# A change to a kernel

A Trainium2 kernel in Tile. Each change is traced through the code before it is run; then its result is given, and at the end why.

## The inputs

From the reference program:

~~~python
kernel_name = 'mk_pixart_seq_d1_seqx_r4_5fe24f'
~~~

The reference program's inputs, by name, type and shape:

~~~text
x: float32 [16, 256, 256]
cond_1024: float32 [16, 256]
ctx_1024: float32 [16, 256, 256]
L0_xcond_W_mod: float32 [256, 1536]
L0_xcond_b_mod: float32 [1536]
L0_xcond_W_qkv: float32 [256, 768]
L0_xcond_b_qkv: float32 [768]
L0_xcond_W_proj: float32 [256, 256]
L0_xcond_b_proj: float32 [256]
L0_xcond_W_qc: float32 [256, 256]
L0_xcond_b_qc: float32 [256]
L0_xcond_W_kvc: float32 [256, 512]
L0_xcond_b_kvc: float32 [512]
L0_xcond_W_cproj: float32 [256, 256]
L0_xcond_b_cproj: float32 [256]
L0_xcond_W_mlp1: float32 [256, 1024]
L0_xcond_b_mlp1: float32 [1024]
L0_xcond_W_mlp2: float32 [1024, 256]
L0_xcond_b_mlp2: float32 [256]
~~~

## The kernel

This version passes the check below. Parts that the changes do not touch are left out, as marked.

~~~python
from collections import defaultdict
from itertools import chain
from contextlib import ExitStack
import concourse.bass as bass
import concourse.tile as tile
from concourse import mybir
from concourse.masks import make_identity
from concourse._compat import with_exitstack
F32 = mybir.dt.float32
F32R = mybir.dt.float32r
AF = mybir.ActivationFunctionType
ALU = mybir.AluOpType
AX = mybir.AxisListType
P = 128
EPS = 1e-6
@with_exitstack
def pixart_block(
    ctx: ExitStack,
    tc: tile.TileContext,
    x, cond, ctxt,
    W_mod, b_mod, W_qkv, W_proj, b_proj, W_qc, W_kvc,
    W_cproj, b_cproj, W_mlp1, W_mlp2, b_mlp2, bias_rows,
    out,
):
    nc = tc.nc
    B, N, H = x.shape
    NH = 16
    HD = H // NH
    SCALE = HD ** -0.5
    NT = N // P
    KC = H // P
    MLP = W_mlp1.shape[1]
    NF = MLP // P
    class InOrder:
        def __init__(self, eng, on):
            self.eng, self.on = eng, on
        def __getattr__(self, op):
            f = getattr(self.eng, op)
            def issue(*a, **k):
                i = f(*a, **k)
                return tc.keep_in_program_order(i) if self.on else i
            return issue
    E_ = {'M': ((-17, -12, -10, -1, 1), (0, 3, 4, 7, 9), (8, 11, 13, 15)), 'CUT': 8, 'LN': {'s': 'pool', 'c': 'pool', 'q': 'pool'}, 'ON': (1, 1, 1), 'L0': -16, 'L1': 1, 'S0': -7, 'A0': 0, 'T0': 1, 'H': (7, 11, 14, 15), 'S1': 5, 'A1': 7, 'L2': 9, 'T1': 9, 'S2': 32, 'AP': 23, 'DV': (0, 1), 'HP': (1, 0), 'BZ': {}, 'AV': {1: [(1, 2), (1, 3)], 9: [(0, 0), (0, 1)]}, 'AHEAD': (0, 0, 0, 0, 0, 2), 'W1P': [(-9, 1), (-8, 1), (-7, 1), (-6, 1), (-5, 1), (-5, 5), (-4, 3), (-3, 1), (-3, 3), (-3, 5), (-3, 7), (-2, 1), (-2, 2), (-2, 5)], 'W2P': [(-4, 7), (-3, 0), (-3, 4), (-3, 6), (-3, 7), (-2, 2), (-2, 4), (-2, 6), (-1, 0), (-1, 1)], 'XP': 1, 'IL': 1, 'MF': 0, 'SH': 4, 'RAMP': 1, 'HA': 1, 'MP': 16, 'W': (7, 1, 0, 0), 'PRE': 'z0qp z0kp load rest ld2 one0 silu b12 brow L0a turn L0b b4 L0d scale T0t sc1 hik lok L1a T0h L1b T0l b4 shift hiq K0a L1d bk loq K0m K0h K0x0 K0x1 K0y0p K0y1p T1t K0l T1h K0l0 K0l1 bq T1l Q0a Q0m Q0h Q0x0 Q0y0p Q0x1 Q0y1p Q0l Q0l0 Q0l1 z1kp z1qp K1a K1b hiv lov Q1a Q1b K1x0 K1x1 K1y0 K1y1 K1l K1l0 K1l1 Q1x0 Q1x1 Q1y0 Q1y1 Q1l Q1l0 Q1l1 L2a L2b L2c V0a V0b bv b9 ld3', 'SL': {(-1, 0): 'V1a', (-1, 1): 'T2t T2h T2p vone z2kp z2qp', (-1, 2): 'V1b', (-1, 3): 'rest', (-1,4): 'M0 rest one1 ld4', (-1, 5): 'K2a L3a', (-1, 6): 'K2m L3b L3p L3c', (-1, 7): 'd3 one2 rest', (0, 0): 'd6 rest', (0, 1): 'rest', (0, 2): 'd3', (0, 4): 'rest', (1, 0): 'rest', (1, 5): 'rest', (1, 7): 'rest'}}
    PE = InOrder(nc.tensor, True)
    ACT, DVE, POOL, SP = (InOrder(e, True) for e in (nc.scalar, nc.vector, nc.gpsimd, nc.sync))
    const = ctx.enter_context(tc.tile_pool(name="const", bufs=1))
    work = ctx.enter_context(tc.tile_pool(name="work", bufs=2))
    dram = ctx.enter_context(tc.tile_pool(name="dram", bufs=2, space=bass.MemoryType.DRAM))
    psum = ctx.enter_context(tc.tile_pool(name="psum", bufs=2, space=bass.MemoryType.PSUM))
    LONG, SHORT = "gen", "tr"
    ps_turn = [0]
    def ps_gen(name, tag=None):
        if tag is None and ps_turn[0] is not None:
            ps_turn[0] ^= 1
            tag = (SHORT, LONG)[ps_turn[0]]
        tag = tag or SHORT
        return psum.tile([P, 512], F32, tag=tag, name=name, bufs=2)
    wz = const.tile([P, P], F32, name="wz")
    DVE.memset(wz, 0.0)
    ident = const.tile([P, P], F32, name="ident")
    make_identity(nc, ident)
    mhalf = const.tile([P, 2], F32, name="mhalf")
    POOL.memset(mhalf, -0.5)
    big = [const.tile([P, 2, 8, N], F32R, name=f"big{i}") for i in range(3)]
    vts = [const.tile([P, NT, NH, 32], F32, name=f"v{i}") for i in range(3)]
    mxs = [const.tile([P, 160], F32, name=f"mx{i}") for i in range(3)]
    for t_ in mxs:
        POOL.memset(t_, 0.0)
    wself = const.tile([P, 16, H], F32R, name="wself")
    ones = const.tile([8, N], F32, name="ones")
    DVE.memset(ones, 1.0)
    BMOD, BQKV, BQC, BKVC, BM1 = 0, 12, 18, 20, 24
    ct_ = work.tile([B, 2, H], F32, tag="qkh", name="c_sb", bufs=3)
    c_sb, th = ct_[:, 0], ct_[:, 1]
    SP.dma_start(c_sb, cond)
    X = {}
    def tok(ap, b):
        return ap[b].rearrange("(t p) h -> p t h", p=P)
    def load_x(b):
        X[b] = work.tile([P, NT, H], F32, tag="x", name=f"x_{b}", bufs=5)
        SP.dma_start(X[b], tok(x, b))
    brow = const.tile([32, P], F32, name="brow")
    def stage(w_ap, c0, name, tag="pt", bufs=5, t=None, q=SP):
        if t is None:
            t = work.tile([P, KC, H], F32, tag=tag, name=name, bufs=bufs)
        q.dma_start(t, w_ap[:, c0:c0 + H].rearrange("(k p) c -> p k c", p=P))
        return t
    def split(hi, lo, src, eng=POOL, hp=0):
        (DVE, POOL, ACT)[E_['HP'][hp]].tensor_copy(hi, src) if E_['HP'][hp] < 2 else ACT.copy(hi, src)
        eng.tensor_tensor(lo, src, hi, ALU.subtract)
    def wtile(name, c):
        return [const.tile([P, KC, c], F32R, name=f"{name}{s}") for s in ("h", "l")]
# ... lines 93 to 95 left out
    cpT = const.tile([P, 12, B], F32, name="cpT")
    bqkv = const.tile([P, 6, B], F32, name="bqkv")
    sc1 = const.tile([P, 2, 2, B], F32, name="sc1")
    bT = const.tile([P, 32], F32, name="bT")
    sT = const.tile([P, KC, B], F32, name="sT")
    cb = const.tile([P, H], F32, name="cb")
    gd = dram.tile([B, 4, H], F32, name="gd", bufs=1)
    cd = dram.tile([1, H], F32, name="cd", bufs=1)
    st = psum.tile([P, 2, 512], F32, tag="st", name="st", bufs=1)
    sp = [psum.tile([P, 512], F32, tag=f"s{r}", name=f"s{r}", bufs=1) for r in range(2)]
    spots = []
    def cols(dst, src, rhs, bias, name):
        pst = st[:, len(spots) % 2, 2 * B * len(spots):]
        spots.append(name)
        n = 0
        for w in src:
            for t in range(w.shape[2] // P):
                for k in range(KC):
                    PE.matmul(pst[:, n * B:(n + 1) * B], w[:, k, t * P:(t + 1) * P], rhs[:, k],
                              start=(k == 0), stop=(k == KC - 1))
                n += 1
        DVE.tensor_tensor(dst, pst[:, :n * B].rearrange("p (n b) -> p n b", b=B),
                          bias.unsqueeze(2).to_broadcast([P, n, B]), ALU.add)
    def cols_wide(dst, w, lhs, bias, name):
        row = work.tile([B, H], F32, tag="xg", name=f"row_{name}")
        pst = ps_gen(f"ps_{name}")
        for k in range(KC):
            PE.matmul(pst[:B, :H], lhs[:, k], w[:, k], start=(k == 0), stop=(k == KC - 1))
        ACT.copy(row, pst[:B, :H])
        yield
        pst = ps_gen(f"psc_{name}")
        for n in range(KC):
            PE.transpose(pst[:, n * B:(n + 1) * B], row[:, n * P:(n + 1) * P], ident[:B, :B])
        DVE.tensor_tensor(dst, pst[:, :KC * B].rearrange("p (n b) -> p n b", b=B),
                          bias.unsqueeze(2).to_broadcast([P, KC, B]), ALU.add)
    def busy(n, where):
        for _ in range(n):
            PE.matmul(where[:, :P], wz, wz, start=True, stop=True)
    ts = [work.tile([P, 2, KC, H], F32, tag="pt", name=f"wf{i}", bufs=5) for i in range(3)]
    wm0, wm1, wk, wq, wv = (ts[i // 2][:, i % 2] for i in range(5))
    dummy = const.tile([P, 2], F32, name="dummy")
    def f_load():
        X[0] = work.tile([P, NT, H], F32, tag="x", name="x_0", bufs=5)
        ACT.dma_start(X[0], tok(x, 0))
        stage(W_mod, H, "", t=wm1)
        SP.dma_start(brow, bias_rows)
        stage(W_qkv, H, "", t=wk)
        stage(W_mod, 0, "", t=wm0)
        stage(W_qkv, 0, "", t=wq)
        load_x(1)
        stage(W_qkv, 2 * H, "", t=wv)
    def f_silu():
        ACT.activation(dummy, mhalf, AF.Tanh)
        ACT.activation(th, c_sb, AF.Tanh, scale=0.5)
        DVE.scalar_tensor_tensor(th, th, 1.0, c_sb, ALU.add, ALU.mult)
    def f_turn():
        pst = st[:, 1, 480:]
        for k in range(KC):
            PE.transpose(pst[:, k * B:(k + 1) * B], th[:, k * P:(k + 1) * P], ident[:B, :B])
        ACT.mul(sT.rearrange("p k b -> p (k b)"), pst[:, :KC * B], 0.5)
    def f_brow():
        pst = sp[1][:, :32]
        PE.transpose(pst[:, :32], brow, ident[:32, :32])
        ACT.copy(bT, pst[:, :32])
    def f_scale():
        cols(cpT[:, 2:4], [wm1], sT, bT[:, BMOD + 2:BMOD + 4], "scale")
    def f_sc1():
        DVE.tensor_scalar(sc1[:, 0], cpT[:, 2:4], 1.0, None, ALU.add)
    def f_shift():
        cols(cpT[:, 0:2], [wm0], sT, bT[:, BMOD:BMOD + 2], "shift")
    def f_b(i):
        w = (wq, wk, wv)[i]
        cols(bqkv[:, 2 * i:2 * i + 2], [w], cpT, bT[:, BQKV + 2 * i:BQKV + 2 * i + 2], "b" + "qkv"[i])
    def f_hi(i):
        ACT.copy((Wq, Wk, Wv)[i][0], (wq, wk, wv)[i])
    def f_lo(i):
        w = (Wq, Wk, Wv)[i]
        (POOL if i < 2 else DVE).tensor_tensor(w[1], (wq, wk, wv)[i], w[0], ALU.subtract)
    def setup_rest():
        gb = work.tile([B, 2, 2, H], F32, tag="pt", name="gb", bufs=5)
        gA, bb = gb[:, 0], gb[:, 1]
        bc = const.tile([1, H], F32, name="bc")
# ... lines 178 to 183 left out
        pst = ps_gen("ps_ga")
# ... lines 185 to 188 left out
        pst = ps_gen("ps_pb")
# ... lines 190 to 195 left out
        pst = ps_gen("ps_cb")
# ... lines 197 to 216 left out
    def layernorm(src, name):
        o = Box()
        def stats():
            o.st = work.tile([P, NT, 6], F32, tag="bnst", name=f"st_{name}")
            for t in range(NT):
                DVE.bn_stats(o.st[:, t], src()[:, t])
        def rstd(power=True):
            o.mv = work.tile([P, NT, 2], F32, tag="bnmv", name=f"mv_{name}")
            for t in range(NT):
                DVE.bn_aggr(o.mv[:, t], o.st[:, t])
            o.rs = work.tile([P, NT], F32, tag="rstd", name=f"rs_{name}")
            if power:
                o.pow()
        def pow():
            POOL.tensor_scalar(o.rs, o.mv[:, :, 1], EPS, None, ALU.add)
            POOL.tensor_tensor(o.rs, o.rs, mhalf, ALU.pow)
        def apply(eng=E_['LN'].get(name[0])):
            o.xn = work.tile([P, NT, H], F32, tag="xn", name=f"xn_{name}", bufs=3)
            if eng == "act":
                nb = work.tile([P, NT], F32, tag="nb", name=f"nb_{name}")
                DVE.scalar_tensor_tensor(nb, o.mv[:, :, 0], -1.0, o.rs, ALU.mult, ALU.mult)
            for t in range(NT):
                if eng == "act":
                    ACT.activation(o.xn[:, t], src()[:, t], AF.Identity, bias=nb[:, t:t + 1],
                                   scale=o.rs[:, t:t + 1])
                else:
                    (DVE if eng == "dve" else POOL).tensor_scalar(
                        o.xn[:, t], src()[:, t], o.mv[:, t, 0:1], o.rs[:, t:t + 1],
                        ALU.subtract, ALU.mult)
        o.steps, o.pow = [stats, rstd, apply], pow
        return o
    def whole(pieces, o):
        for i, p in enumerate(pieces):
            PE.transpose(o.ps[:, i * P:(i + 1) * P], p, ident)
    HALF = 0.53
    def after(name):
        gate = PE.nop()
        tc.add_manual_dep(gate.ins, name, mybir.DependencyInfo(
            mybir.DependencyClass.Sync, mybir.DependencyReason.DATA), reason="one bank, two halves of the array")
    def half_turns(pieces, o):
        done = []
        def half(h):
            rows = slice(64 * h, 64 * h + 64)
            for i, p in enumerate(pieces):
                if i == 0 and done:
                    after(done[0])
                ins = PE.transpose(o.ps[:, i * P + 64 * h:i * P + 64 * h + 64], p[rows], ident[rows, rows])
                if i == len(pieces) - 1:
                    done.append(ins.ins.name)
                yield HALF
        return half(0), half(1)
    def transposed(src, name, scale=None, pool=False):
        o = Box()
        def pieces():
            o.ps = ps_gen(f"psT_{name}", SHORT)
            return [src()[:, t, f * P:(f + 1) * P] for f in range(KC) for t in range(NT)]
        def turn():
            whole(pieces(), o)
        def halves():
            return half_turns(pieces(), o)
        def evac():
            y = o.y = work.tile([P, KC, N], F32, tag="y", name=f"y_{name}", bufs=2)
            if scale is None:
                ACT.copy(y.rearrange("p k n -> p (k n)"), o.ps)
            else:
                for f in range(KC):
                    ACT.activation(y[:, f], o.ps[:, f * N:(f + 1) * N], AF.Identity, scale=scale[f])
        def cut():
            hi = work.tile([P, KC, N], F32R, tag="xTh", name=f"xTh_{name}", bufs=5)
            lo = work.tile([P, KC, N], F32R, tag="xTl", name=f"xTl_{name}", bufs=5)
            o.xT = (hi, lo)
            POOL.tensor_copy(hi, o.y)
            POOL.tensor_tensor(lo, o.y, hi, ALU.subtract)
        def high():
            hi = work.tile([P, KC, N], F32R, tag="xTh", name=f"xTh_{name}", bufs=5)
            lo = work.tile([P, KC, N], F32R, tag="xTl", name=f"xTl_{name}", bufs=5)
            o.xT = (hi, lo)
            if scale is None:
                ACT.copy(hi.rearrange("p k n -> p (k n)"), o.ps)
            else:
                for f in range(KC):
                    ACT.activation(hi[:, f], o.ps[:, f * N:(f + 1) * N], AF.Identity, scale=scale[f])
        def low():
            hi, lo = o.xT
            if scale is None:
                DVE.tensor_tensor(lo.rearrange("p k n -> p (k n)"), o.ps,
                                  hi.rearrange("p k n -> p (k n)"), ALU.subtract)
            else:
                for f in range(KC):
                    DVE.scalar_tensor_tensor(lo[:, f], o.ps[:, f * N:(f + 1) * N], scale[f],
                                             hi[:, f], ALU.mult, ALU.subtract)
        def low_pool():
            hi, lo = o.xT
            y = work.tile([P, KC, N], F32, tag="y", name=f"y_{name}", bufs=2)
            if scale is None:
                ACT.copy(y.rearrange("p k n -> p (k n)"), o.ps)
            else:
                for f in range(KC):
                    ACT.activation(y[:, f], o.ps[:, f * N:(f + 1) * N], AF.Identity, scale=scale[f])
            POOL.tensor_tensor(lo, y, hi, ALU.subtract)
        o.parts = [turn, high, low]
        o.low_pool = low_pool
        o.turn, o.high, o.low = turn, high, low_pool if pool else low
        o.halves, o.evac, o.cut = halves, evac, cut
        return o
    def mm3(dst, W, f, xT):
        n = 0
        for k in range(KC):
            for a, b in ((W[0], xT[0]), (W[0], xT[1]), (W[1], xT[0])):
                PE.matmul(dst, a[:, k, f * P:(f + 1) * P], b[:, k],
                          start=(n == 0), stop=(n == 3 * KC - 1))
                n += 1
    def mm3_tok(dst, xT, t, W, kn=KC, start=True, stop=True):
        n = 0
        for k in range(kn):
            for a, b in ((xT[0], W[0]), (xT[0], W[1]), (xT[1], W[0])):
                PE.matmul(dst, a[:, k, t * P:(t + 1) * P], b[:, k],
                          start=(start and n == 0), stop=(stop and n == 3 * kn - 1))
                n += 1
# ... lines 336 to 339 left out
        for low in (False, True):
# ... lines 341 to 355 left out
    def lane0(x):
        if x:
            x.ps, x.fresh = ps_gen(f"ps_{x.name}", LONG), True
        return lane(x, 0) if x else iter(())
    def lane1(y):
        return lane(y, 1) if y else iter(())
    def take(it, n):
        for _ in range(n):
            yield next(it, 1)
    def beside(a, b):
        ab, at = [chain(*a), chain(*b)], [0, 0]
        while min(at) < 1e9:
            i = at[1] < at[0]
            at[i] += next(ab[i], 1e9)
    def to_stack(W, src, bias, dst, which, name):
        o = Box()
        lo_row = (2, 1)[which]
        o.W, o.src, o.tok, o.name = W, src, False, name
        def first():
            o.ps = ps_gen(f"ps_{name}", LONG)
            mm3(o.ps[:, 0:N], W, 0, src.xT)
        def third():
            mm3(o.ps[:, N:], W, 1, src.xT)
        def second():
            third()
            high()
        def high():
            o.hi = work.tile([P, KC, N], F32R, tag="qkh", name=f"h_{name}", bufs=3)
            for f in range(KC):
                ACT.activation(o.hi[:, f], o.ps[:, f * N:(f + 1) * N], AF.Identity, bias=bias[f])
        def low():
            o.lo = work.tile([P, KC, N], F32R, tag="qkl", name=f"l_{name}", bufs=3)
            for f in range(KC):
                DVE.scalar_tensor_tensor(o.lo[:, f], o.ps[:, f * N:(f + 1) * N], bias[f], o.hi[:, f],
                                         ALU.add, ALU.subtract)
        def low_pool():
            o.lo = work.tile([P, KC, N], F32R, tag="qkl", name=f"l_{name}", bufs=3)
            y = work.tile([P, KC, N], F32, tag="A", name=f"y_{name}", bufs=1)
            for f in range(KC):
                ACT.activation(y[:, f], o.ps[:, f * N:(f + 1) * N], AF.Identity, bias=bias[f])
            POOL.tensor_tensor(o.lo, y, o.hi, ALU.subtract)
        def send(f, part, q=SP):
            row = f * 64 + ((0, 3 - lo_row)[part] if part < 2 else lo_row)
            q.dma_start(dst[row:row + 4 * HD - 3:4].bitcast(F32), (o.hi if part < 2 else o.lo)[:, f].bitcast(F32))
        def send_all():
            for part in range(3):
                for f in range(KC):
                    send(f, part)
        o.send = send
        o.parts = [first, second, low]
        o.third = third
        o.low_pool = low_pool
        o.high, o.low = high, low
        o.send_high = lambda: [send(f, part) for part in range(2) for f in range(KC)]
        o.send_low = lambda: [send(f, 2) for f in range(KC)]
        o.steps = [first, second, lambda: (low(), send_all())]
        return o
    def to_v(W, src, vt, name):
        o = Box()
        o.W, o.src, o.tok, o.name = W, src, True, f"v_{name}"
        def first():
            o.ps = ps_gen(f"psv_{name}", SHORT)
            mm3_tok(o.ps[:, 0:H], src.xT, 0, W)
        def second():
            mm3_tok(o.ps[:, H:], src.xT, 1, W)
            keep()
        def keep():
            ACT.copy(vt[:, :, :, 0:HD], o.ps.rearrange("p (t h i) -> p t h i", t=NT, h=NH))
        o.steps = [first, second]
        o.keep = keep
        return o
    X1 = {}
    G = {}
    X2d = dram.tile([B, N, H], F32, name="x2d", bufs=1)
    def load(u):
        if u.kind == "s":
            load_x(u.b)
        else:
            u.ct = work.tile([P, NT, H], F32, tag="c", name=f"c_{u.b}")
            SP.dma_start(u.ct, tok(ctxt, u.b))
    def bc_t(ap):
        return ap.unsqueeze(1).to_broadcast([P, NT, H])
    def build_pre(u):
        b = u.b
        u.mx = mxs[u.n % 3]
        if u.kind == "s":
            ln = layernorm(lambda: X[b], f"s{b}")
            u.ln = [ln]
            T = transposed(lambda: ln.xn, f"s{b}", [sc1[:, 0, f, b:b + 1] for f in range(KC)])
# ... lines 445 to 448 left out
        else:
# ... lines 450 to 454 left out
            u.T = [Tc, Tx]
            u.K = to_stack(Wkc, Tc, [bT[:, BKVC + f:BKVC + f + 1] for f in range(KC)], u.k, 1, f"kc{b}")
            u.Q = to_stack(Wqc, Tx, [bT[:, BQC + f:BQC + f + 1] for f in range(KC)], u.q, 0, f"qc{b}")
            u.V = to_v(Wvc, Tc, u.v, f"c{b}")
    def build_post(u):
        b, name = u.b, f"{u.kind}{u.b}"
        W = Wp if u.kind == "s" else Wcp
        o = Box()
        def begin():
            if u.kind == "c":
                return
            G[b] = work.tile([P, 2, H], F32, tag="g", name=f"g_{b}", bufs=3)
            SP.dma_start(G[b].rearrange("p a h -> p (a h)"),
                         gd[b, 0:2].rearrange("a h -> (a h)").partition_broadcast(P))
        def gate():
            if u.kind == "c":
                return
            o.xg = work.tile([P, NT, H], F32, tag="xg", name=f"xg_{b}")
            POOL.tensor_tensor(o.xg, X[b], bc_t(G[b][:, 1]), ALU.add)
        def pieces(hf):
            o.ps = ps_gen(f"psA{hf}_{name}", SHORT)
            return [u.oT[hf][:, r, t * P:(t + 1) * P] for t in range(NT) for r in range(2)]
        def turn(hf):
            whole(pieces(hf), o)
        def halves(hf):
            return half_turns(pieces(hf), o)
        def norm(hf):
            if hf == 0:
                o.A = work.tile([P, NT, H], F32, tag="A", name=f"A_{name}", bufs=1)
            pv = o.ps.rearrange("p (x h c) -> p x h c", x=4, h=4)
            rc = work.tile([P, 4, 4, 1], F32, tag="rc", name=f"rc{hf}_{name}")
            DVE.reciprocal(rc, pv[:, :, :, HD:HD + 1])
            A = o.A.rearrange("p t (r f) -> p (t r) f", r=2)[:, :, 64 * hf:64 * hf + 64]
            DVE.tensor_tensor(A.rearrange("p x (h i) -> p x h i", h=4),
                              pv[:, :, :, 0:HD], rc.to_broadcast([P, 4, 4, HD]), ALU.mult)
        aT = transposed(lambda: o.A, f"a{name}", pool=True)
        def proj(half):
            if half == 0:
                o.ps = ps_gen(f"psP_{name}")
            for t in range(NT):
                for k in range(KC):
                    for a, b in (((1, 0),) if half else ((0, 0), (0, 1))):
                        PE.matmul(o.ps[:, t * H:(t + 1) * H], aT.xT[a][:, k, t * P:(t + 1) * P], W[b][:, k],
                                  start=(half == t == k == b == 0), stop=(half == 1 and t == NT - 1 and k == KC - 1),
                                  skip_group_check=True)
        def end():
            t1 = work.tile([P, NT, H], F32, tag="t1", name=f"t1_{name}")
            o.t1 = t1
            ACT.copy(t1.rearrange("p t h -> p (t h)"), o.ps)
        def add():
            t1 = o.t1
            if u.kind == "s":
                POOL.tensor_tensor(t1, t1, bc_t(G[b][:, 0]), ALU.mult)
                X1[b] = work.tile([P, NT, H], F32, tag="x1", name=f"x1_{b}", bufs=5)
                POOL.tensor_tensor(X1[b], o.xg, t1, ALU.add)
            else:
                POOL.tensor_tensor(t1, t1, X1[b], ALU.add)
                o.out = t1
        def store():
            if u.kind == "c":
                SP.dma_start(tok(X2d, b), o.out)
        o.W, o.src, o.tok, o.name = W, aT, True, f"P_{name}"
        o.aT, o.begin, o.gate, o.turn, o.norm, o.proj, o.end, o.add, o.store = aT, begin, gate, turn, norm, proj, end, add, store
        u.post, o.halves = o, halves
        o.hurry = u.kind == "s" and b in (0, B - 1)
    def heads(g):
        return [(par, 2 * g + j) for j in range(2) for par in range(2)]
    turn_of_s = [0]
    def side(home, r):
        return home[r] if isinstance(home, (list, tuple)) else home[:, r]
    def s_tile(u, g, par, t, bank=None, home=sp):
        alone = bank is None
        if alone:
            turn_of_s[0] ^= 1
            bank = turn_of_s[0]
        apart = isinstance(home, (list, tuple))
        for j in range(2):
            PE.matmul(side(home, bank)[:, j * N:(j + 1) * N],
                      u.q[par * 64:par * 64 + 63, 2 * g + j, t * P:(t + 1) * P],
                      u.k[par * 64:par * 64 + 63, 2 * g + j, :], start=True, stop=True)
            if j == 0:
                yield 1
        mx = u.mx[:, 128 * (g // 2):128 * (g // 2) + 16].rearrange("p (r a t) -> p r a t", r=2, a=4)
        a = slice(2 * (g % 2), 2 * (g % 2) + 2)
# ... lines 539 to 544 left out
        yield 1
    def m_part(u, hf):
        u.pm = ps_gen(f"psm_{u.n}_{hf}", SHORT)
        PE.transpose(u.pm[:, :P], u.mx[:, 32 * hf:32 * hf + P], ident)
        m_send(u, hf)
    def m_halves(u, hf):
        o = Box()
        o.ps = u.pm = ps_gen(f"psm_{u.n}_{hf}", SHORT)
        return half_turns([u.mx[:, 32 * hf:32 * hf + P]], o)
    def m_send(u, hf):
        m = work.tile([P, P], F32R, tag="m", name=f"m_{u.n}_{hf}", bufs=1)
        at = 96 * hf
        ACT.mul(m[at:at + 16], u.pm[at:at + 16, :P], -1.0)
        SP.dma_start(u.q[63:128:64, 4 * hf:4 * hf + 4, :].bitcast(F32), m[at:at + 16].bitcast(F32))
    def t_part(u, pair, par, st):
        for c in range(NT):
            PE.matmul(side(st, par)[:, c * N:(c + 1) * N],
                      u.k[par * 64:par * 64 + 64, pair, c * P:(c + 1) * P],
                      u.q[par * 64:par * 64 + 64, pair, :], start=True, stop=True)
            if c == 0:
                yield 1
        yield 1
    def exp(u, pair, st):
        u.pt[pair] = work.tile([P, 2, NT, N], F32, tag="pt", name=f"pt_{u.n}_{pair}", bufs=5)
        if isinstance(st, list):
            for r in range(2):
                ACT.activation(u.pt[pair][:, r].rearrange("p c n -> p (c n)"), st[r], AF.Exp, scale=SCALE)
            return
        ACT.activation(u.pt[pair].rearrange("p r c n -> p (r c n)"), st.rearrange("p r n -> p (r n)"),
                       AF.Exp, scale=SCALE)
    later = []
    def exps():
        for f in later:
            f()
        later.clear()
    def in_turn(*pieces):
        for _ in range(2):
            for f in pieces:
                next(f)
    def av_part(u, g):
        if g % 2 == 0:
            u.po = ps_gen(f"o_{u.n}_{g}", SHORT).rearrange("p (g n) -> p g n", g=2)
        for c in range(NT):
            for h in range(4):
                par, pair = g % 2, g // 2 * 4 + h
                PE.matmul(u.po[h * 32:(h + 1) * 32, g % 2], u.v[:, c, par * 8 + pair], u.pt[pair][:, par, c],
                          start=(c == 0), stop=(c == NT - 1), tile_position=(0, h * 32))
        if g % 2 == 1:
            oT = work.tile([P, 2, N], F32, tag="oT", name=f"oT_{u.n}_{g}")
            last = u.n == nu - 1 and g == 3
            (DVE.tensor_copy if last else ACT.copy)(oT.rearrange("p g n -> p (g n)"),
                                                    u.po.rearrange("p g n -> p (g n)"))
            u.oT.append(oT)
# ... lines 598 to 608 left out
        u.oT, u.pt = [], {}
        units.append(u)
    nu = len(units)
    M = {}
    def mlp_load(b):
        m = M[b] = Box()
        m.h, m.hT = {}, {}
        m.xt = work.tile([P, NT, H], F32, tag="x", name=f"x2_{b}", bufs=5)
        SP.dma_start(m.xt, tok(X2d, b))
        m.ln = layernorm(lambda: m.xt, f"m{b}")
    def mlp_bias(b):
        POOL.tensor_tensor(M[b].xt, M[b].xt, bc_t(cb), ALU.add)
    def mlp_stats(b):
        M[b].ln.steps[0]()
        M[b].ln.steps[1]()
    def mlp_apply(b):
        M[b].ln.steps[2]("dve")
    def mlp_residual(b):
        m = M[b]
        m.g = work.tile([P, 2, H], F32, tag="g", name=f"gm_{b}", bufs=3)
        SP.dma_start(m.g.rearrange("p a h -> p (a h)"),
                     gd[b, 2:4].rearrange("a h -> (a h)").partition_broadcast(P))
        m.xg = work.tile([P, NT, H], F32, tag="xg", name=f"xmg_{b}")
        DVE.tensor_tensor(m.xg, m.xt, bc_t(m.g[:, 1]), ALU.add)
    def mlp_T(b):
        m = M[b]
        pst = ps_gen(f"psT_m{b}", SHORT)
# ... lines 636 to 639 left out
        y = work.tile([P, KC, N], F32, tag="y", name=f"xTf_m{b}", bufs=2)
        hi, lo = (Wkc, Wqc)[b % 2]
# ... lines 642 to 646 left out
        else:
            for f in range(KC):
                ACT.activation(hi[:, f], pst[:, f * N:(f + 1) * N], AF.Identity,
                               bias=cpT[:, 6 + f, b:b + 1], scale=sc1[:, 1, f, b:b + 1])
        DVE.tensor_tensor(lo, y, hi, ALU.subtract)
        m.xT = (hi, lo)
    NCH = NF // 2
    def mlp_first(b, c, park=None):
        ph = ps_gen(f"ph_{b}_{c}", LONG).rearrange("p (j n) -> p j n", j=2)
        for j in range(2):
            mm3(ph[:, j], W1, 2 * c + j, M[b].xT)
        if park is not None:
            kept = work.tile([P, 2, N], F32, tag=park[0], name=f"hk_{b}_{c}", bufs=park[1])
            for j in range(2):
                f = BM1 + 2 * c + j
                DVE.tensor_scalar(kept[:, j], ph[:, j], bT[:, f:f + 1], None, ALU.add)
            ph = kept
        M[b].h[c] = ph
    def mlp_gelu(b, c):
        ph = M[b].h.pop(c)
        hf = work.tile([P, 2, N], F32, tag="pt", name=f"hf_{b}_{c}", bufs=5)
        hh = work.tile([P, 2, N], F32R, tag="qkh", name=f"hh_{b}_{c}", bufs=3)
        hl = work.tile([P, 2, N], F32R, tag="qkl", name=f"hl_{b}_{c}", bufs=3)
        for dst in (hf, hh):
            if b == 0:
                ACT.activation(dst, ph, AF.Gelu_apprx_tanh)
                continue
            for j in range(2):
                f = BM1 + 2 * c + j
                ACT.activation(dst[:, j], ph[:, j], AF.Gelu_apprx_tanh, bias=bT[:, f:f + 1])
        POOL.tensor_tensor(hl, hf, hh, ALU.subtract)
        M[b].hT[c] = (hh, hl)
    def mlp_second(b, c):
        m = M[b]
# ... lines 681 to 686 left out
        if c == NCH - 1:
            t1 = work.tile([P, NT, H], F32, tag="t1", name=f"mt_{b}")
            for t in range(NT):
                DVE.tensor_tensor(t1[:, t], m.po[t], m.g[:, 0], ALU.mult)
            y = work.tile([P, NT, H], F32, tag="x1", name=f"y_{b}", bufs=5)
# ... lines 692 to 696 left out
    def mlp_w1():
# ... lines 698 to 708 left out
        mod = (x for p in parts for x in (p, p))
        def cut(j):
            c = slice(j * H, (j + 1) * H)
            split(W1[0][:, :, c], W1[1][:, :, c], wf[j], hp=1)
# ... lines 713 to 726 left out
    def mlp_w2():
        wf = []
        for j in range(4):
            wf.append(work.tile([P, 2, H], F32, tag="x", name=f"w2_{j}", bufs=5))
# ... lines 731 to 733 left out
        gB, bb = [work.tile([B, 2, H], F32, tag="c", name=n) for n in ("gB", "bb2")]
# ... lines 735 to 740 left out
        pst = ps_gen("ps_gm")
# ... lines 742 to 749 left out
    at = defaultdict(list)
    w1, w2, rest = mlp_w1(), mlp_w2(), setup_rest()
    u0, u1 = units[:2]
    def one_rows(i):
        for par in range(2):
            SP.dma_start(big[i][par * 64 + 63:par * 64 + 64, 1].bitcast(F32), ones)
    u2 = units[2]
    word = {}
    for n, v in (("0", u0), ("1", u1), ("2", u2)):
# ... lines 759 to 765 left out
        word["L" + n + "e"] = lambda v=v: v.ln[0].steps[2]("act")
        word["T" + n + "a"] = lambda v=v: (v.T[0].turn(), v.T[0].high())
        word["T" + n + "b"] = v.T[0].low
    for n, v in (("0", u0), ("1", u1), ("2", u2)):
        word["T" + n + "t"], word["T" + n + "h"], word["T" + n + "l"] = v.T[0].parts
        word["T" + n + "p"] = v.T[0].low_pool
        for c in "KQ":
            o = getattr(v, c)
            word[c + n + "l"] = o.parts[2]
            word[c + n + "m"], word[c + n + "h"] = o.third, o.high
            word[c + n + "p"] = o.low_pool
            for f in range(KC):
                for q, k in enumerate("xyl"):
                    word[f"{c}{n}{k}{f}"] = lambda o=o, q=q, f=f: o.send(f, q)
                    word[f"{c}{n}{k}{f}p"] = lambda o=o, q=q, f=f: o.send(f, q, POOL)
            word[c + n + "s"] = lambda o=o: [o.send(f, q) for f in range(KC) for q in range(3)]
    for n in range(2):
# ... lines 783 to 788 left out
    for n in range(3):
        for h, c in enumerate("qk"):
            for e, q in (("", DVE), ("p", POOL)):
                word[f"z{n}{c}{e}"] = lambda n=n, h=h, q=q: q.memset(big[n][:, h].bitcast(F32), 0.0)
    for n in range(40):
        word[f"b{n}"] = lambda n=n: busy(n, sp[0])
        word[f"d{n}"] = lambda n=n: busy(n, ps_gen("ps_warm", SHORT))
        word[f"c{n}"] = lambda n=n: busy(n, st[:, 1])
    for n in (2, 3, 4):
        word[f"ld{n}"] = lambda n=n: load(units[n])
    u3 = units[3]
    for k, f in zip("abpc", (u3.ln[0].steps[0], lambda: u3.ln[0].steps[1](False), u3.ln[0].pow, u3.ln[0].steps[2])):
        word["L3" + k] = f
    word["M0"] = lambda: m_part(u0, 0)
    word["rest"] = lambda: next(rest, None)
    word["vone"] = lambda: [POOL.memset(v[:, :, :, HD:], 1.0) for v in vts]
    for n, f in (("load", f_load), ("silu", f_silu), ("turn", f_turn), ("brow", f_brow),
                 ("scale", f_scale), ("sc1", f_sc1), ("shift", f_shift)):
        word[n] = f
    for i in range(3):
        for n, f in (("b", f_b), ("hi", f_hi), ("lo", f_lo)):
            word[n + "qkv"[i]] = lambda f=f, i=i: f(i)
    for w in E_['PRE'].split():
        word[w]()
    for p, ws in E_['SL'].items():
        at[p] += [word[w] for w in ws.split()]
    ACT.on, POOL.on, SP.on = E_['ON']
    at_end = defaultdict(list)
    def end(p, f, *a):
        at_end[p // 16 - 1, p % 16].append(lambda: f(*a))
    for b, ps in enumerate(E_['M']):
        for p, f in zip(ps, (mlp_load, mlp_bias, mlp_stats, mlp_apply, mlp_T)):
            end(p, f, b)
    for c, p in enumerate(E_['H']):
        end(p, mlp_first, 0, c, (("c", 2), ("x1", 5))[c // 2])
    def unit(n):
        return units[n] if 0 <= n < nu else None
    def visit(n, k, home=sp):
        v, e = unit(n + 1), k
        s = t = none
        if v:
            s = [s_tile(v, e // 2, par, e % 2, par, home) for par in range(2)]
        if n >= 0:
            bank = sp if n == nu - 1 and k % 2 else st
            t = [t_part(units[n], k, par, bank) for par in range(2)]
            later.append(lambda: exp(units[n], k, bank))
        return s, t
    none = (), ()
    PLAN = [
        ("kh", "s t m1", "m1 t s", "m1s kH E o1 add gate kl"),
        ("c1", "s t Q12", "t P2 s P10", "L1 ld kL E"),
        ("", "s t T pe A1 V3", "s t Q4 T A1 Q1", "hadd E L2 Te Tc c2"),
        ("", "s t V9", "Q1 t s Q6", "E L3 n1"),
        ("qh store", "s t", "s t qH", "E o0 ql h1 qL"),
        ("", "t s a E m0 K6", "t s V4 a m0 V2", "ae ac m0s h2 e5 lc s1"),
        ("", "s t K1 A0 K5 U E", "V2 t s V4 U A0", "begin e6 Vk Ue s6"),
        ("", "s W t P12", "K2 t s K1 W K9", "E We n0 Uc whole Wc"),
    ]
    lanes = {}
    def beat(n, k):
        if n < 0:
            s, t = visit(n, k, (st, sp)[k % 2])
            beside([s[0]], [s[1]])
            return
        cur, prev, nxt = unit(n), unit(n - 1), unit(n + 1)
        q2, q3, q4 = (v if v and v.n >= m else None
                      for v, m in zip(map(unit, (n + 2, n + 3, n + 4)), (1, 2, 3)))
        p1, p2, p3 = (v and v.post for v in map(unit, (n - 1, n - 2, n - 3)))
        apart = n > nu - 4
        if n - 2 > nu - 5:
            p2 = None
        if n - 3 > nu - 5 or p3 and p3.hurry:
            p3 = None
        lc = q4 if q4 and q4.kind == "c" else None
        ls = q4 if q4 and q4.kind == "s" else None
        lx = q3 if q3 and q3.kind == "c" else None
        late = lx and lx.b in (0, 1, B - 2, B - 1)
# ... lines 866 to 870 left out
        ln = lambda v, i: lambda *a: v.ln[i].steps
        def attention(v, hf):
            if v:
                av_part(v, 2 * hf)
                av_part(v, 2 * hf + 1)
        def whole_proj():
            if prev and apart:
                for f in (lambda: p1.proj(0), lambda: p1.proj(1), p1.end, p1.add, p1.store):
                    f()
        on = lambda v, f: f if v else lambda: None
        T1 = lx and (lx.T[1],)
        do = {
            "E": exps, "o1": lambda: attention(prev, 1), "o0": lambda: attention(cur, 0), "whole": whole_proj,
            "kh": on(q2, lambda: q2.K.high()), "kl": on(q2, lambda: q2.K.low()),
            "kH": on(q2, lambda: q2.K.send_high()), "kL": on(q2, lambda: q2.K.send_low()),
            "qh": on(q2, lambda: q2.Q.high()), "ql": on(q2, lambda: q2.Q.low()),
            "qH": on(q2, lambda: q2.Q.send_high()), "qL": on(q2, lambda: q2.Q.send_low()),
            "Vk": on(q2, lambda: q2.V.keep()),
            "m1s": lambda: m_send(cur, 1), "m0s": on(nxt, lambda: m_send(nxt, 0)),
            "Te": on(q3, lambda: q3.T[0].evac()), "Tc": on(q3, lambda: q3.T[0].cut()),
            "Ue": on(lx and not hurry, lambda: lx.T[1].evac()), "Uc": on(lx and not hurry, lambda: lx.T[1].cut()),
            "We": on(hurry, lambda: lx.T[1].evac()), "Wc": on(hurry, lambda: lx.T[1].cut()),
            "ae": on(p1, lambda: p1.aT.evac()), "ac": on(p1, lambda: p1.aT.cut()),
            "n1": on(p1, lambda: p1.norm(1)), "n0": lambda: cur.post.norm(0),
            "pe": on(p2, lambda: p2.end()), "hadd": on(p2 and p2.hurry, lambda: p2.add()),
            "add": on(p3, lambda: p3.add()), "gate": on(p1, lambda: p1.gate()),
            "store": on(p3, lambda: p3.store()), "begin": lambda: cur.post.begin(),
            "ld": on(ls and n > 0, lambda: load(ls)),
            "lc": on(c5 and c5.kind == "c", lambda: load(c5)),
            "c1": on(lc, lambda: lc.ln[0].steps[0]()),
            "c2": on(lc, lambda: [f() for f in lc.ln[0].steps[1:]]),
            "s1": on(ls, lambda: ls.ln[0].steps[0]()),
            "s6": on(ls, lambda: [f() for f in ls.ln[0].steps[1:]]),
            "e5": on(early, lambda: early.ln[1].steps[0]()),
            "e6": on(early, lambda: [f() for f in early.ln[1].steps[1:]]),
            "L1": on(late, lambda: lx.ln[1].steps[0]()), "L2": on(late, lambda: lx.ln[1].steps[1]()),
            "L3": on(late, lambda: lx.ln[1].steps[2]("act")),
            "h1": on(hurry, lambda: [f() for f in lx.ln[1].steps[:2]]),
            "h2": on(hurry, lambda: lx.ln[1].steps[2]("act")),
        }
        turn = {
            "m1": lambda: m_halves(cur, 1), "m0": on(nxt, lambda: m_halves(nxt, 0)),
            "T": on(q3, lambda: q3.T[0].halves()),
            "U": on(lx and not hurry, lambda: lx.T[1].halves()), "W": on(hurry, lambda: lx.T[1].halves()),
            "A1": on(p1, lambda: p1.halves(1)), "A0": lambda: cur.post.halves(0),
            "a": on(p1, lambda: p1.aT.halves()),
        }
        on_x = {"Q": (q2, "Q"), "V": (q2, "V"), "K": (q3, "K"), "P": (None if apart else p1, None)}
        on_y = {"Q": (q2, "Q"), "V": (q2, "V"), "K": (q3, "K"), "P": (p2, None)}
        def piece(word, i, visits, made):
            c, num = word[0], word[1:]
            if word in visits:
                yield from visits[word][i]
            elif word in do:
                do[word]()
            elif c in on_x and num:
                v, f = (on_x, on_y)[i][c]
                if v:
                    key = (v if f is None else getattr(v, f)), i
                    if key not in lanes:
                        lanes[key] = (lane0, lane1)[i](key[0])
                    yield from take(lanes[key], int(num))
                else:
                    yield from [1] * int(num)
# ... lines 935 to 938 left out
        before, x, y, then = PLAN[k]
# ... lines 940 to 952 left out
        ACT.on = E_['ON'][0] or n >= nu - 1
# ... lines 954 to 965 left out
    av_part(last, 2)
    av_part(last, 3)
    o = last.post
    pst = iter([lambda: o.turn(1), lambda: o.norm(1),
                lambda: (o.aT.turn(), o.aT.high()), o.aT.low,
                lambda: o.proj(0), lambda: o.proj(1), lambda: (o.end(), o.add(), o.store())])
    chunks = [(b, c) for b in range(B) for c in range(NCH)]
    mlp_first(*chunks[4])
# ... lines 974 to 977 left out
    for i, (b, c) in enumerate(chunks):
        ACT.on = i < E_['AP']
        if i + 1 < len(chunks):
            mlp_gelu(*chunks[i + 1])
        if c == 0 and 0 < b < B - 1:
            mlp_T(b + 1)
        if i > 3 and i + 2 < len(chunks):
            mlp_first(*chunks[i + 2])
        if i > 0:
            mlp_second(*chunks[i - 1])
        for _, f in zip(range(1), pst):
# ... lines 989 to 998 left out
_P = 'L0_xcond_'
_INS = ['x', 'cond_1024', 'ctx_1024'] + [_P + n for n in (
    'W_mod', 'b_mod', 'W_qkv', 'W_proj', 'b_proj', 'W_qc', 'W_kvc',
    'W_cproj', 'b_cproj', 'W_mlp1', 'W_mlp2', 'b_mlp2')] + ['bias_rows']
_OUTS = [((16, 256, 256), 'float32')]
def _layout(inputs):
    import numpy as _np
    def heads_inner(a):
        s = a.shape
        return a.reshape(s[:-1] + (s[-1] // 128, 8, 16)).swapaxes(-1, -2).reshape(s)
# ... lines 1009 to 1016 left out
def kernel(**inputs):
# ... lines 1018 to 1024 left out
    for name, a in _layout(inputs).items():
        arrays[f"in_{name}_dram"] = a
        args.append(nc.dram_tensor(f"in_{name}_dram", a.shape, _mybir.dt.from_np(a.dtype), kind="ExternalInput").ap())
    for i, (shape, dtype) in enumerate(_OUTS):
        dt = _mybir.dt.from_np(_np.dtype(dtype))
        args.append(nc.dram_tensor(f"out_{i}_dram", shape, dt, kind="ExternalOutput").ap())
# ... lines 1031 to 1035 left out
~~~

## The check

Each version is built for the chip and then run in the instruction-level simulator with its race detector on. The run must end, and the outputs must be finite and agree with the reference within bounds. A version can fail by a data race, a semaphore race, a deadlock, NaN or inf, wrong values, a read of memory that it has not written, or a refusal by the build. The simulator fills memory that was never written with NaN and refuses most reads of bytes that still belong to an earlier tile. Tile gives a tile its slot at its first write; tiles of one tag take their slots in the order in which the code first writes them, while other ready work may be reordered; a deadlock over slots is found when the kernel is built.

## Change 1, to the kernel above

~~~diff
--- before.py
+++ after.py
@@ -67,10 +67,12 @@
     for t_ in mxs:
         POOL.memset(t_, 0.0)
     wself = const.tile([P, 16, H], F32R, name="wself")
+    sums = const.tile([64, N], F32, name="sums")
+    POOL.memset(sums, 1.0)
     ones = const.tile([8, N], F32, name="ones")
     DVE.memset(ones, 1.0)
     BMOD, BQKV, BQC, BKVC, BM1 = 0, 12, 18, 20, 24
-    ct_ = work.tile([B, 2, H], F32, tag="qkh", name="c_sb", bufs=3)
+    ct_ = work.tile([B, 2, H], F32, tag="qkh", name="c_sb")
     c_sb, th = ct_[:, 0], ct_[:, 1]
     SP.dma_start(c_sb, cond)
     X = {}
@@ -254,9 +256,12 @@
         tc.add_manual_dep(gate.ins, name, mybir.DependencyInfo(
             mybir.DependencyClass.Sync, mybir.DependencyReason.DATA), reason="one bank, two halves of the array")
     def half_turns(pieces, o):
-        done = []
+        done, busy = [], []
         def half(h):
             rows = slice(64 * h, 64 * h + 64)
+            while busy and not done:
+                yield HALF / 2
+            busy.append(h)
             for i, p in enumerate(pieces):
                 if i == 0 and done:
                     after(done[0])
@@ -380,20 +385,14 @@
             third()
             high()
         def high():
-            o.hi = work.tile([P, KC, N], F32R, tag="qkh", name=f"h_{name}", bufs=3)
+            o.hi = work.tile([P, KC, N], F32R, tag="qkh", name=f"h_{name}")
             for f in range(KC):
                 ACT.activation(o.hi[:, f], o.ps[:, f * N:(f + 1) * N], AF.Identity, bias=bias[f])
         def low():
-            o.lo = work.tile([P, KC, N], F32R, tag="qkl", name=f"l_{name}", bufs=3)
+            o.lo = work.tile([P, KC, N], F32R, tag="qkl", name=f"l_{name}")
             for f in range(KC):
                 DVE.scalar_tensor_tensor(o.lo[:, f], o.ps[:, f * N:(f + 1) * N], bias[f], o.hi[:, f],
                                          ALU.add, ALU.subtract)
-        def low_pool():
-            o.lo = work.tile([P, KC, N], F32R, tag="qkl", name=f"l_{name}", bufs=3)
-            y = work.tile([P, KC, N], F32, tag="A", name=f"y_{name}", bufs=1)
-            for f in range(KC):
-                ACT.activation(y[:, f], o.ps[:, f * N:(f + 1) * N], AF.Identity, bias=bias[f])
-            POOL.tensor_tensor(o.lo, y, o.hi, ALU.subtract)
         def send(f, part, q=SP):
             row = f * 64 + ((0, 3 - lo_row)[part] if part < 2 else lo_row)
             q.dma_start(dst[row:row + 4 * HD - 3:4].bitcast(F32), (o.hi if part < 2 else o.lo)[:, f].bitcast(F32))
@@ -404,7 +403,6 @@
         o.send = send
         o.parts = [first, second, low]
         o.third = third
-        o.low_pool = low_pool
         o.high, o.low = high, low
         o.send_high = lambda: [send(f, part) for part in range(2) for f in range(KC)]
         o.send_low = lambda: [send(f, 2) for f in range(KC)]
@@ -420,7 +418,7 @@
             mm3_tok(o.ps[:, H:], src.xT, 1, W)
             keep()
         def keep():
-            ACT.copy(vt[:, :, :, 0:HD], o.ps.rearrange("p (t h i) -> p t h i", t=NT, h=NH))
+            ACT.copy(vt[:, :, :, 0:2 * HD:2], o.ps.rearrange("p (t h i) -> p t h i", t=NT, h=NH))
         o.steps = [first, second]
         o.keep = keep
         return o
@@ -471,23 +469,43 @@
                 return
             o.xg = work.tile([P, NT, H], F32, tag="xg", name=f"xg_{b}")
             POOL.tensor_tensor(o.xg, X[b], bc_t(G[b][:, 1]), ALU.add)
-        def pieces(hf):
-            o.ps = ps_gen(f"psA{hf}_{name}", SHORT)
-            return [u.oT[hf][:, r, t * P:(t + 1) * P] for t in range(NT) for r in range(2)]
-        def turn(hf):
-            whole(pieces(hf), o)
-        def halves(hf):
-            return half_turns(pieces(hf), o)
-        def norm(hf):
+        def spread(hf):
             if hf == 0:
-                o.A = work.tile([P, NT, H], F32, tag="A", name=f"A_{name}", bufs=1)
-            pv = o.ps.rearrange("p (x h c) -> p x h c", x=4, h=4)
-            rc = work.tile([P, 4, 4, 1], F32, tag="rc", name=f"rc{hf}_{name}")
-            DVE.reciprocal(rc, pv[:, :, :, HD:HD + 1])
-            A = o.A.rearrange("p t (r f) -> p (t r) f", r=2)[:, :, 64 * hf:64 * hf + 64]
-            DVE.tensor_tensor(A.rearrange("p x (h i) -> p x h i", h=4),
-                              pv[:, :, :, 0:HD], rc.to_broadcast([P, 4, 4, HD]), ALU.mult)
-        aT = transposed(lambda: o.A, f"a{name}", pool=True)
+                o.num = work.tile([P, 2, N], F32, tag="num", name=f"num_{name}")
+            SP.dma_start(o.num[64 * hf:64 * hf + 64], u.oT[hf][0:P:2])
+            SP.dma_start(sums[8 * hf:8 * hf + 8], u.oT[hf][1:P:32])
+        def sum_turn():
+            o.ps = ps_gen(f"psS_{name}", SHORT)
+            for t in range(NT):
+                PE.transpose(o.ps[:, 64 * t:64 * t + 64], sums[:, t * P:(t + 1) * P], ident[0:64, 0:64])
+                yield HALF
+        def recip():
+            o.rc = work.tile([P, NT, 8, 2], F32, tag="rc", name=f"rc_{name}")
+            DVE.reciprocal(o.rc.rearrange("p t a r -> p t (a r)"),
+                           o.ps.rearrange("p (t n) -> p t n", n=64)[:, 0:NT, 0:16])
+        def expand():
+            o.rx = work.tile([P, 2, NT, 8, HD], F32, tag="y", name=f"rx_{name}", bufs=2)
+            for r in range(2):
+                ACT.copy(o.rx[:, r], o.rc[:, :, :, r].unsqueeze(3).to_broadcast([P, NT, 8, HD]))
+        aT = Box()
+        def pieces():
+            aT.ps = ps_gen(f"psB_{name}", SHORT)
+            return [o.rx[:, r, t].rearrange("p a d -> p (a d)") for r in range(2) for t in range(NT)]
+        def turn():
+            whole(pieces(), aT)
+        def halves():
+            return half_turns(pieces(), aT)
+        def norm():
+            aT.y = o.num
+            DVE.tensor_tensor(aT.y.rearrange("p k n -> p (k n)"), o.num.rearrange("p k n -> p (k n)"),
+                              aT.ps, ALU.mult)
+        def cut():
+            hi = work.tile([P, KC, N], F32R, tag="xTh", name=f"xTh_a{name}", bufs=5)
+            lo = work.tile([P, KC, N], F32R, tag="xTl", name=f"xTl_a{name}", bufs=5)
+            aT.xT = (hi, lo)
+            POOL.tensor_copy(hi, aT.y)
+            POOL.tensor_tensor(lo, aT.y, hi, ALU.subtract)
+        aT.halves, aT.cut = halves, cut
         def proj(half):
             if half == 0:
                 o.ps = ps_gen(f"psP_{name}")
@@ -514,8 +532,9 @@
             if u.kind == "c":
                 SP.dma_start(tok(X2d, b), o.out)
         o.W, o.src, o.tok, o.name = W, aT, True, f"P_{name}"
-        o.aT, o.begin, o.gate, o.turn, o.norm, o.proj, o.end, o.add, o.store = aT, begin, gate, turn, norm, proj, end, add, store
-        u.post, o.halves = o, halves
+        o.aT, o.begin, o.gate, o.proj, o.end, o.add, o.store = aT, begin, gate, proj, end, add, store
+        o.spread, o.sum_turn, o.recip, o.expand, o.turn, o.norm = spread, sum_turn, recip, expand, turn, norm
+        u.post = o
         o.hurry = u.kind == "s" and b in (0, B - 1)
     def heads(g):
         return [(par, 2 * g + j) for j in range(2) for par in range(2)]
@@ -665,8 +684,8 @@
     def mlp_gelu(b, c):
         ph = M[b].h.pop(c)
         hf = work.tile([P, 2, N], F32, tag="pt", name=f"hf_{b}_{c}", bufs=5)
-        hh = work.tile([P, 2, N], F32R, tag="qkh", name=f"hh_{b}_{c}", bufs=3)
-        hl = work.tile([P, 2, N], F32R, tag="qkl", name=f"hl_{b}_{c}", bufs=3)
+        hh = work.tile([P, 2, N], F32R, tag="xTh", name=f"hh_{b}_{c}", bufs=5)
+        hl = work.tile([P, 2, N], F32R, tag="xTl", name=f"hl_{b}_{c}", bufs=5)
         for dst in (hf, hh):
             if b == 0:
                 ACT.activation(dst, ph, AF.Gelu_apprx_tanh)
@@ -773,7 +792,6 @@
             o = getattr(v, c)
             word[c + n + "l"] = o.parts[2]
             word[c + n + "m"], word[c + n + "h"] = o.third, o.high
-            word[c + n + "p"] = o.low_pool
             for f in range(KC):
                 for q, k in enumerate("xyl"):
                     word[f"{c}{n}{k}{f}"] = lambda o=o, q=q, f=f: o.send(f, q)
@@ -801,7 +819,7 @@
         word["L3" + k] = f
     word["M0"] = lambda: m_part(u0, 0)
     word["rest"] = lambda: next(rest, None)
-    word["vone"] = lambda: [POOL.memset(v[:, :, :, HD:], 1.0) for v in vts]
+    word["vone"] = lambda: [POOL.memset(v[:, :, :, 1::2], 1.0) for v in vts]
     for n, f in (("load", f_load), ("silu", f_silu), ("turn", f_turn), ("brow", f_brow),
                  ("scale", f_scale), ("sc1", f_sc1), ("shift", f_shift)):
         word[n] = f
@@ -835,14 +853,14 @@
         return s, t
     none = (), ()
     PLAN = [
-        ("kh", "s t m1", "m1 t s", "m1s kH E o1 add gate kl"),
+        ("kh", "s t m1", "m1 t s", "m1s kH E o1 d1 add gate kl"),
         ("c1", "s t Q12", "t P2 s P10", "L1 ld kL E"),
-        ("", "s t T pe A1 V3", "s t Q4 T A1 Q1", "hadd E L2 Te Tc c2"),
-        ("", "s t V9", "Q1 t s Q6", "E L3 n1"),
+        ("", "s t T pe V3", "s t Q4 T Q1", "hadd E L2 Te Tc c2"),
+        ("", "s t S V9", "Q1 t s Q6", "rc E rx L3"),
         ("qh store", "s t", "s t qH", "E o0 ql h1 qL"),
-        ("", "t s a E m0 K6", "t s V4 a m0 V2", "ae ac m0s h2 e5 lc s1"),
-        ("", "s t K1 A0 K5 U E", "V2 t s V4 U A0", "begin e6 Vk Ue s6"),
-        ("", "s W t P12", "K2 t s K1 W K9", "E We n0 Uc whole Wc"),
+        ("", "t s a E m0 K6", "t s V4 a m0 V2", "mu ac m0s h2 e5 lc s1"),
+        ("", "s t K6 U E", "V2 t s V4 U", "begin d0 e6 Vk Ue s6"),
+        ("", "s W t P12", "K2 t s K1 W K9", "E We Uc whole Wc"),
     ]
     lanes = {}
     def beat(n, k):
@@ -890,8 +908,9 @@
             "Te": on(q3, lambda: q3.T[0].evac()), "Tc": on(q3, lambda: q3.T[0].cut()),
             "Ue": on(lx and not hurry, lambda: lx.T[1].evac()), "Uc": on(lx and not hurry, lambda: lx.T[1].cut()),
             "We": on(hurry, lambda: lx.T[1].evac()), "Wc": on(hurry, lambda: lx.T[1].cut()),
-            "ae": on(p1, lambda: p1.aT.evac()), "ac": on(p1, lambda: p1.aT.cut()),
-            "n1": on(p1, lambda: p1.norm(1)), "n0": lambda: cur.post.norm(0),
+            "mu": on(p1, lambda: p1.norm()), "ac": on(p1, lambda: p1.aT.cut()),
+            "rc": on(p1, lambda: p1.recip()), "rx": on(p1, lambda: p1.expand()),
+            "d1": on(p1, lambda: p1.spread(1)), "d0": lambda: cur.post.spread(0),
             "pe": on(p2, lambda: p2.end()), "hadd": on(p2 and p2.hurry, lambda: p2.add()),
             "add": on(p3, lambda: p3.add()), "gate": on(p1, lambda: p1.gate()),
             "store": on(p3, lambda: p3.store()), "begin": lambda: cur.post.begin(),
@@ -912,7 +931,7 @@
             "m1": lambda: m_halves(cur, 1), "m0": on(nxt, lambda: m_halves(nxt, 0)),
             "T": on(q3, lambda: q3.T[0].halves()),
             "U": on(lx and not hurry, lambda: lx.T[1].halves()), "W": on(hurry, lambda: lx.T[1].halves()),
-            "A1": on(p1, lambda: p1.halves(1)), "A0": lambda: cur.post.halves(0),
+            "S": on(p1, lambda: (p1.sum_turn(), none)),
             "a": on(p1, lambda: p1.aT.halves()),
         }
         on_x = {"Q": (q2, "Q"), "V": (q2, "V"), "K": (q3, "K"), "P": (None if apart else p1, None)}
@@ -966,8 +985,8 @@
     av_part(last, 2)
     av_part(last, 3)
     o = last.post
-    pst = iter([lambda: o.turn(1), lambda: o.norm(1),
-                lambda: (o.aT.turn(), o.aT.high()), o.aT.low,
+    o.spread(1)
+    pst = iter([lambda: (list(o.sum_turn()), o.recip(), o.expand()), lambda: (o.turn(), o.norm()), lambda: o.aT.cut(),
                 lambda: o.proj(0), lambda: o.proj(1), lambda: (o.end(), o.add(), o.store())])
     chunks = [(b, c) for b in range(B) for c in range(NCH)]
     mlp_first(*chunks[4])
~~~

### Trace

1. The hunks in order.
 - New const `sums` [64, 256] F32, set to 1.0; `ct_` loses `bufs=3` (tag `qkh`).
 - `half_turns` gains a `busy` list and a waiting loop.
 - `to_stack`: `qkh`/`qkl` go to the pool's 2 slots; `low_pool` is removed (tag `A`).
 - `to_v.keep` writes even columns of `vt`.
 - `build_post`: `spread`, `sum_turn`, `recip`, `expand`, new `pieces`, `norm`, `cut` (tags `num`, `rc`, `y`, `xTh`, `xTl`, PSUM tag `tr`).
 - `mlp_gelu`: `hh`/`hl` move to `xTh`/`xTl`.
 - The word for `low_pool` goes; `vone` writes odd columns.
 - PLAN and `do`/`turn` words change; the tail is rewritten.

2. Space per partition. `sums` adds 1024 B, and `num` (2·256·4 = 2048 B, 2 slots) adds 4096 B. `rc` grows from 64 to 128 B, two slots: 128 B. `qkh` and `qkl` each lose one 2048 B slot, 4096 B. Tag `A` (1 slot, 2048 B) has no printed user left. `rx` is 2·2·8·16·4 = 2048 B, the size of the other `y` tiles. Net: 5248 − 6144, a saving.

3. V layout. `vt[:, :, :, 0:2 * HD:2]` is 0, 2, …, 30: 16 columns. `1::2` is the other 16. Every one of the 32 weight columns in `u.v[:, c, par * 8 + pair]` is therefore written, V by ACT and ones by POOL, on disjoint 4-byte elements. Row 32h+2i of `po` is dim i of a head's numerator and row 32h+1 is its sum. Closed by `vone`, which stands in slot (-1, 1), before any `av_part`.

4. `spread` indices. `oT[hf][32h+2i, par, n]` holds head par·8 + 4hf + h, because `pair = g // 2 * 4 + h`. `u.oT[hf][0:P:2]` has 64 partitions; row 16h+i lands at `num[64hf+16h+i, par, n]`. That is channel par·128 + 64hf + 16h + i, the order that the old `A` view gave.
 `u.oT[hf][1:P:32]` takes partitions 1, 33, 65, 97: [4, 2, 256], 2048 elements, into `sums[8hf:8hf+8]`, also 2048. Does the unequal shape matter? `send` moves a [128, 256] source into a [16, 8, 256] destination whose row i·8+j must be element (i, j), so a DMA here pairs elements in flat order. Partition 8hf+2h+par then gets the sum. No view written here steps partitions in a later dim, the case the Trainium skill's DMA page warns of.

5. `sum_turn`. Input [64, 128], identity [64, 64], output [128, 64]; t=0 goes to columns 0–63 and t=1 to 64–127. Rows 16–63 of `sums` were never written by a DMA; are they NaN? `POOL.memset(sums, 1.0)` closes it. Both transposes contract rows 0–63, so they share a row tile in their one bank, and the row-tile collision of the Trainium skill's PSUM page does not arise between them.

6. `recip` and `expand`. `o.ps` is [128, 512], viewed as 8 by 64; `[:, 0:NT, 0:16]` stays inside the 128 written columns. Index 2a+r means a = 4hf+h and r = par, which is `rc`'s (a, r). DVE has one PSUM input. The ACT copy reads [P, 2, 8, 16] with a last step of 0 and writes SBUF, with three free dims on each side. `rx[:, r, t]` flattened is a·16+d, so its transpose has channel a·16+d on partitions, and order r then t gives column r·256 + t·128. This matches `num[p, k, n]` element by element.

7. `norm` multiplies `o.num` by `aT.ps` in place: one SBUF input and one PSUM input, equal access on source and output. `cut` has POOL reading only SBUF. `aT.xT` is the name that `proj` reads. `aT.ps` and `o.ps` are separate, so a later `psP` does not replace the broadcast sums.

8. Order over beats, unit m. d0 is in beat (m, 6), after o0 in (m, 4). d1 is in (m+1, 0), after o1 in the same list. S is in x of (m+1, 3), then rc, E, rx. `a` is in (m+1, 5), then mu and ac. P12 follows in beat 7, and the rest in (m+2, 1). Each reader follows its writer. `sums` is single: the next d0 is at (m+1, 6), after S at (m+1, 3), and Tile's write-after-read wait holds that DMA behind the PE. `num` lives from (m, 6) to (m+1, 5); two slots suffice.

9. Slots of `y`. Te/Tc open and finish theirs in beat 2, rx holds one from beat 3 to the turn in 5, and Ue/Uc or We/Wc come in 6–7. At most one other tile is live beside rx, with two slots. In the ACT queue E stands before rx and needs t matmuls already listed; rx needs DVE's `recip`, which needs S and d1. No cycle appears.

10. Slots of `qkh`, now 2. In PRE, `c_sb` ends at `turn`; K0h, its sends and K0l precede Q0h's last use; K1b follows K0l. Thus K0 is free when the third high tile is written. In beats, K's high tile serves kh, kH and kl (0); Q's serves qh, qH, ql (4). `qkl` likewise ends at `kL` and `qL`. With `hh` moved away, no MLP tile competes. No word in PRE or SL names the deleted low pool: `K0y0p` is a send, and `T2p` belongs to `transposed`, which keeps its own.

11. `xTh`/`xTl` in the tail. At trip i the live `hh` are i−1, i, i+1: three. `cut` on trip 0 adds one until `proj(1)` on trip 2. At most four against five slots, so trips 0 to 2 do not stall; the last trips hold fewer.

12. `half_turns`. Can the waiting loop spin for ever? The first starter finds `busy` empty and never waits; the second yields `HALF / 2`, so `beside` advances its clock and returns to the first. With four pieces the first appends to `done` after its fourth transpose; with one piece, at once. The second then passes through `after(done[0])`, whose wait is on an earlier PE instruction. The new form always gates the second half, so two row tiles never write the bank at once. The local `busy` hides the helper only in that function.

13. PSUM `tr`. In beat 5, psB and psm are two tiles for two slots; psS was read by `rc` in beat 3, and po is copied out by ACT. DVE's `mu` releases psB without depending on psm. The tail calls sum_turn, recip, expand, then turn and norm in the next entry of `pst`, so each short tile is read where it is made.

14. Left out: the lines of `beat` that use the `turn` entries. "S" yields `(p1.sum_turn(), none)` and stands only in x, so index 0 is the generator; how a missing p1 is treated there cannot be seen. The hidden lines of `lane` also read the post object; `src` and `ps` keep their names.

15. Weighing. No fault was met on data, order, slots or legality. The riskiest access is the transpose of all 64 rows of `sums` when only 16 are real; it is closed by `POOL.memset(sums, 1.0)`. Next is the 4×2-to-8 DMA, closed by the flat order that `send` relies on. The forecast is that the version passes, with the hidden beat code as the remaining doubt.

Verdict before the run: it passes the check (chance of passing: 82 in 100).

### Result

The version passed the check.

## Why change 1 passed

A near version failed with a data race:

~~~text
PsumBankConflict: PSUM bank conflict (core 0): PE WRITE(psT_q1_2163) and the earlier PE WRITE(psT_q1_2163) both use PSUM bank 5, partitions 0-31, and nothing orders them: the earlier instruction is PE instruction #1184 and engine PE is only synchronized with PE instructions through #1159. PSUM collision: two Tensor Engine matmuls from different row tiles (stationary operands at SBUF partitions 0 and 64, tiling mode 64x128) write the same PSUM bank quadrant (partitions 0-127 and 0-127) without ordering. The PE array runs different row tiles of one tiling mode concurrently; on trn2 this is NRT error 1004 (PSUM_COLLISION) at 4 or more fp32 columns per matmul and silently wrong sums at 1-2 colum [cut]
~~~

From that version to this one:

~~~diff
--- before.py
+++ after.py
@@ -257,7 +257,10 @@
             mybir.DependencyClass.Sync, mybir.DependencyReason.DATA), reason="one bank, two halves of the array")
     def half_turns(pieces, o):
-        done = []
+        done, busy = [], []
         def half(h):
             rows = slice(64 * h, 64 * h + 64)
+            while busy and not done:
+                yield HALF / 2
+            busy.append(h)
             for i, p in enumerate(pieces):
                 if i == 0 and done:
~~~

The likeliest place to break is the pair of half transposes into one PSUM tile. `half(0)` reads rows 0–63 and `half(1)` rows 64–127, so they are two row tiles writing one bank. The Trainium skill's PSUM page says row tiles may not do that at once and that software must order them; the message reports the same rule.

The near version gated a half only by `if i == 0 and done`. If the second half starts before the first has appended to `done`, no gate is issued. Its message fits: `psT_q1` conflicts with itself, operands at partitions 0 and 64, the earlier write being PE instruction #1184 while PE is synchronized only through #1159.

`psT_q1` is likely a `U` turn. At one unit per lane item, the new `"s t K6 U E"` reaches U at 2+2+6 = 10, and `"V2 t s V4 U"` at 2+2+2+4 = 10: a tie, so the halves alternate. The old `"s t K1 A0 K5 U E"` put four transposes of 0.53 first, 12.12 against 10, so the y half issued all its pieces before the x half began. The lane costs are left out, so the tie is likely, not proved.

The passing version has `while busy and not done:`, which makes the second starter yield until `done` is filled; `after(done[0])` then always runs.

On a chip. No chip run of this version is shown, and a pass in the simulator leaves that open.

The trace in hindsight. The forecast was right. Step 12 decided it: "The new form always gates the second half". It did not say why the waiting loop had become needed: dropping `A0` likely left both U turns at 10. Step 15 instead called the `sums` transpose the riskiest access.

Step 9's count beside rx leaves out the `y` tile of `mlp_T`, so that check is incomplete. Recounted: 1024 + 4096 + 128 = 5248 bytes added, 4096 + 2048 = 6144 freed; four of five `xTh` slots in the tail.

Step 14 rested on left-out lines, as did step 10's reading of `K1b`. For the simulator, the pass settles the 4×2-to-8 copy into `sums`; for the build, it settles the handling of "S" with no previous unit and the absence of a slot deadlock.

To carry over. When a schedule change moves paired half-array transposes that write one PSUM bank, recount when each half starts in both streams, and check that the ordering gate is issued whichever half starts first or if they tie.
